# A change to a kernel

A Trainium2 kernel in raw Bass. Each change is traced through the code before it is run; then its result is given, and at the end why.

## The inputs

From the reference program:

~~~python
kernel_name = 'mk_hybrid_d2_jaxref_r8_86ac23'
~~~

The reference program's inputs, by name, type and shape:

~~~text
L0_attn_a_x: float32 [4, 512, 128]
L0_attn_a_Wq: float32 [1024, 128]
L0_attn_a_Wk: float32 [1024, 128]
L0_attn_a_Wv: float32 [1024, 128]
L0_attn_a_Wg: float32 [8, 128]
L0_attn_a_bg: float32 [8]
L0_attn_a_Wo: float32 [128, 1024]
L0_attn_a_qk_gain: float32 []
L0_attn_b_norm1_w: float32 [128]
L0_attn_b_norm2_w: float32 [128]
L0_attn_b_g_wq: float32 [128, 128]
L0_attn_b_g_kv_down: float32 [128, 32]
L0_attn_b_g_k_up: float32 [32, 32]
L0_attn_b_g_v_up: float32 [32, 32]
L0_attn_b_g_wo: float32 [128, 128]
L0_attn_b_l_wq: float32 [128, 128]
L0_attn_b_l_wk: float32 [128, 32]
L0_attn_b_l_wv: float32 [128, 32]
L0_attn_b_l_wo: float32 [128, 128]
L0_ffn_wqkv: float32 [2, 128, 1536]
L0_ffn_q_scale: float32 [2, 64]
L0_ffn_k_scale: float32 [2, 64]
L0_ffn_wo: float32 [2, 512, 128]
L0_ffn_ln_g: float32 [2, 128]
L0_ffn_ln_b: float32 [2, 128]
L0_ffn_w1: float32 [2, 128, 682]
L0_ffn_b1: float32 [2, 682]
L0_ffn_w2: float32 [2, 341, 128]
L0_ffn_b2: float32 [2, 128]
L1_attn_a_Wq: float32 [128, 128]
L1_attn_a_Wk: float32 [128, 128]
L1_attn_a_Wv: float32 [128, 128]
L1_attn_a_Wfc: float32 [128, 128]
L1_attn_b_ln_gamma: float32 [128]
L1_attn_b_ln_beta: float32 [128]
L1_attn_b_q_gamma: float32 [64]
L1_attn_b_k_gamma: float32 [64]
L1_attn_b_w_q: float32 [128, 128]
L1_attn_b_w_k: float32 [128, 128]
L1_attn_b_w_v: float32 [128, 128]
L1_attn_b_w_o: float32 [128, 128]
L1_attn_b_b_o: float32 [128]
L1_ffn_Ws: float32 [8, 128]
L1_ffn_bs: float32 [8]
L1_ffn_W1: float32 [8, 128, 128]
L1_ffn_b1: float32 [8, 128]
L1_ffn_W2: float32 [8, 128, 128]
L1_ffn_b2: float32 [8, 128]
~~~

## The kernel

This version passes the check below. Parts that the changes do not touch are left out, as marked.

~~~python
from contextlib import ExitStack
import numpy as np
import concourse.bass as bass
from concourse import mybir
STAGES = 8
ALU = mybir.AluOpType
ACT = mybir.ActivationFunctionType
F32 = mybir.dt.float32
U32 = mybir.dt.uint32
AX = mybir.AxisListType.X
P = 128
PAIR = 8
NP = 2
NB = 4
S = 512
NT = S // P
D = 128
HA, CH = 8, 64
HEADS = NB * HA
HF, DF = 8, 64
# ... lines 21 to 26 left out
NG, NR, HD = 4, 4, 8
HB = NG * NR
LW = 32
E = 8
TT = NB * NT
# ... lines 32 to 80 left out
WEIGHTS = [("a_qkv", 3072), ("a_wo", 1024), ("a_wg", 8),
# ... lines 82 to 85 left out
           ("c_qkv", 384), ("c_fc", 128),
# ... lines 87 to 89 left out
def program(nc, x_in, w_in, c_in, r_in, out, scratch, c_at):
# ... lines 91 to 93 left out
    with ExitStack() as ctx:
        def sb(name, shape, dt=F32):
            return ctx.enter_context(nc.sbuf_tensor(name, shape, dt))
        Wt, Ct, Rt = sb("weights", [P, w_cols]), sb("consts", [P, c_cols]), sb("rows", [P, r_cols])
        def W(name, a=0, b=None):
            at, w = w_at[name]
            return Wt[:, at + a:at + (w if b is None else b)]
# ... lines 101 to 107 left out
        ps = ctx.enter_context(nc.psum_tensor("ps", [P, 8, 512], F32))
# ... lines 109 to 111 left out
        X = sb("X", [P, TT, D])
        XB = sb("XB", [P, 2 * NT, D])
        Y = sb("Y", [P, TT, D])
        stats = sb("stats", [P, TT, 6])
        mv = sb("mv", [P, TT, 2])
        rstd = sb("rstd", [P, 80])
        xT = sb("xT", [P, S])
        tabs = sb("tabs", [P, 2, 4, NT * DF])
        arena = sb("arena", [P, 24576])
        taken = [0]
        def carve(n):
            at = taken[0]
            taken[0] += n
            assert taken[0] <= 24576, taken
            return arena[:, at:at + n]
# ... lines 127 to 137 left out
        small = sb("small", [P, 6, 16])
# ... lines 139 to 158 left out
        g_ss = sb("g_ss", [P, 2, 16])
        g_small = sb("g_small", [P, 4, 8])
        g_mn, g_ri, g_rs = g_small[:, 0, :], g_small[:, 1, :], g_small[:, 2:4, :]
        g_rstd = sb("g_rstd", [P, 2, NT])
# ... lines 163 to 174 left out
        b_p = carve(2 * 4 * 1280).rearrange("p (z g t) -> p z g t", z=2, g=NG)
        b_vx = carve(2 * NT * P).rearrange("p (k j g d) -> p k j g d", k=2, j=NT, g=NG)
        b_ri = sb("b_ri", [P, NR, NT, NG])
        b_ms, b_rs = sb("b_ms", [P, NT]), sb("b_rs", [P, 84])
        taken[0] = 0
        c_xT = carve(2 * 512).rearrange("p (z t) -> p z t", z=2)
        c_kv = carve(4 * 256).rearrange("p (z n) -> p z n", z=4)
        c_prod = carve(2 * 2048).rearrange("p (z d n) -> p z d n", z=2, d=HD)
        c_mix = carve(2 * 2048).rearrange("p (z n) -> p z n", z=2)
# ... lines 184 to 190 stand in the diff
        m_sq = carve(1024)
        m_qn, m_kn = (carve(512).rearrange("p (j d) -> p j d", j=NT) for _ in range(2))
        m_p = carve(2 * 1024).rearrange("p (z h s) -> p z h s", z=2, h=2)
        m_pT = carve(2 * 1024).rearrange("p (z h j t) -> p z h j t", z=2, h=2, j=NT)
        m_wv = carve(P)
        m_w = carve(2 * P).rearrange("p (h d) -> p h d", h=2)
        m_rs = sb("m_rs", [P, 2, 2])
        m_rn = sb("m_rn", [P, 16])
        taken[0] = 0
# ... lines 200 to 203 left out
        e_back = carve(2048).rearrange("p (i d) -> p i d", i=TT)
        e_ohT = carve(2048)
        e_small = carve(8 * 128).rearrange("p (k i e) -> p k i e", k=8, i=TT)
        e_lg, e_ex, e_pr, e_oh, e_cand, e_tot, e_pre, e_pos = (e_small[:, k] for k in range(8))
        e_m = carve(6 * 16).rearrange("p (k i) -> p k i", k=6)
        e_eo = carve(8)
        e_idx = sb("e_idx", [P, TT], U32)
        names = """lent0 lent1 lent2 lent3 ln_out pow_in pow_out dve_step act_step stage_end
            a_zero a_xT_ps a_xT a_gate_ps a_gate_in a_decay a_gsum a_gamma a_qk a_sq a_ss a_rn a_qn a_kn a_qt a_qT
# ... lines 213 to 219 stand in the diff
        sems = {n: ctx.enter_context(nc.semaphore(n)) for n in own}
        lent = [n for n in own if n[:2] == "a_" or n[:4] == "lent"]
        for stage in ("b_", "c_", "m_"):
            sems.update(zip([n for n in names if n[:2] == stage], [sems[n] for n in lent]))
        s = type("Sems", (), sems)
        batch_go = ctx.enter_context(nc.semaphore("batch_go"))
        batch_done = ctx.enter_context(nc.semaphore("batch_done"))
        batch_seen = ctx.enter_context(nc.semaphore("batch_seen"))
        s_loaded = ctx.enter_context(nc.semaphore("s_loaded"))
# ... lines 229 to 236 left out
        g_names = """zero ln var root4 yt hin pq pk sqq sqk rk rq ss ka qa root qt kt qin kin s ttr exp pt pin
            v vin vx0 vx1 vx2 vx3 pv os ot oin out add sh h2 hnt hnin gate gin val gelu mid b2 down y dve_step pool_step""".split()
        gs = type("GSems", (), {n: ctx.enter_context(nc.semaphore("g_" + n)) for n in g_names})
# ... lines 240 to 259 left out
        def _(pe):
            mm, tr = pe.matmul, pe.transpose
# ... lines 262 to 265 left out
            def linear_attention():
                def turn_x(t):
                    z = (t + 4) // HA
                    pe.wait_ge(gs.ln, z + 1)
                    need(pe, s.a_yT, heads_by(t - 1))
                    for j in range(NT):
                        last = tr(ps[:, 6, j * P:(j + 1) * P], Y[:, NT * z + j, :], ident)
                    last.then_inc(s.a_xT_ps, 1)
                def gates(t):
# ... lines 275 to 277 left out
                    for j in range(NT):
                        last = mm(ps[:, 6, j * HA:(j + 1) * HA], a_xT[:, z % 2, j * P:(j + 1) * P], W("a_wg"),
                                  start=True, stop=True)
                    last.then_inc(s.a_gate_ps, 1)
                def decays(t):
# ... lines 283 to 286 left out
                    for i in range(NT - 1):
                        n, at = 2 * (NT - 1 - i), cross_at(i)
                        to = ps[:, 6, HA * at:HA * (at + n)].rearrange("p (n h) -> p n h", h=HA)
                        mm(to, C("cross"), log(i, n), start=i == 0, stop=True, skip_group_check=True)
                        for j in range(i + 1, NT):
                            k = 2 * (j - i) - 1
                            last = mm(to[:, k:k + 1], C("half0"), log(j, 1), start=False, stop=True,
                                      skip_group_check=True)
                            if j < NT - 1:
                                mm(to[:, k + 1:n], C("ones"), log(j, n - k - 1), start=False, stop=True,
                                   skip_group_check=True)
                    last.then_inc(s.a_gsum, 1)
                def project_qk(n):
# ... lines 300 to 302 left out
                    for c in range(2):
                        for j in range(NT):
                            last = mm(ps[:, c, j * P:(j + 1) * P], a_xT[:, z % 2, j * P:(j + 1) * P],
                                      W("a_qkv", 1024 * c + h * P, 1024 * c + (h + 1) * P), start=True, stop=True)
                    last.then_inc(s.a_qk, 1)
                def project_v(n):
                    z, h = n // HA, n % HA
                    need(pe, s.a_kT, n)
                    for j in range(NT):
                        last = mm(ps[:, 2, j * P:(j + 1) * P], a_xT[:, z % 2, j * P:(j + 1) * P],
                                  W("a_qkv", 2048 + h * P, 2048 + (h + 1) * P), start=True, stop=True)
# ... lines 314 to 326 left out
                def scores(n):
# ... lines 328 to 330 left out
                    for j in range(NT):
                        last = mm(ps[:, 3, j * P:(j + 1) * P], a_qT[:, n % 2, j * P:(j + 1) * P],
# ... lines 333 to 394 left out
            def windows(F):
# ... lines 396 to 481 left out
                def turn_y(g, t):
                    need(pe, gs.os, n0 + tiles_by(t - 2))
                    need(pe, gs.hin, m0 + g)
                    if g < NB:
                        pe.wait_ge(gs.ln, 2 * NB * F + NB + g + 1)
                    else:
                        pe.wait_ge(gs.y, m0 + g - NB + 1)
                    transposes(3, lambda j: Y[:, NT * (g % NB) + j, :]).then_inc(gs.yt, 1)
# ... lines 490 to 542 left out
            def small_heads():
                unit = lambda U: (U // NR, U % NR, U < 16)
                def prepare(k, i):
                    glob = k < NB
                    if i == 0:
                        if glob:
                            pe.wait_ge(gs.ln, 2 * NB + k + 1)
# ... lines 550 to 552 left out
                        transposes(4, lambda j: Y[:, NT * (k % NB) + j, :]).then_inc(s.b_xT_ps, 1)
                    elif i == 2 and glob:
                        pe.wait_ge(s.b_hT, k + 1)
                        need(pe, s.b_kT_in, k)
                        mm(ps[0:32, 5, :], W("b_down"), xT[:, :], start=True, stop=True).then_inc(s.b_lat_ps, 1)
                    elif i == 4:
# ... lines 559 to 562 left out
                        for j in range(NT):
                            t = slice(j * P, (j + 1) * P)
                            mm(ps[:, 4, t], xT[:, t], W("b_gq" if glob else "b_lq"), start=True, stop=True)
                        for j in range(NT):
                            t = slice(j * P, (j + 1) * P)
                            o = ps[:, 5, 64 * j:64 * j + 64]
                            if glob:
                                last = mm(o, b_latT[0:32, t], W("b_up")[0:32, :], start=True, stop=True)
                            else:
                                last = mm(o, xT[:, t], W("b_lkv"), start=True, stop=True)
                        last.then_inc(s.b_kvq, 1)
                    elif i == 12:
                        pe.wait_ge(s.b_rope, k + 1)
                        pe.wait_ge(s.b_qn, k + 1)
                        transposes(4, lambda j: b_qr[:, j, 0:HB, :].rearrange("p h d -> p (h d)"))
                        pe.wait_ge(s.b_kr, k + 1)
                        transposes(5, lambda j: b_kr[:, j].rearrange("p g r d -> p (g r d)")).then_inc(s.b_tps, 1)
                def scores(U, j, gp):
# ... lines 581 to 587 left out
                    for hh in range(2):
                        rows = slice(64 * gp + 32 * hh, 64 * gp + 32 * hh + 32)
                        last = mm(ps[:, 2 * (st % 2) + hh, 0:n], b_kT[rows, k % 2, r, j * P:(j + 1) * P],
                                  b_qT[rows, k % 2, j * P:j * P + n], start=True, stop=True)
                    last.then_inc(s.b_s, 1)
                def values(U, j):
# ... lines 594 to 599 left out
                    for g in range(NG):
                        rows = slice(32 * g, 32 * g + 32)
                        last = mm(ps[rows, 6 + U % 2, j * P:j * P + n], b_vx[:, k % 2, j, g, :],
# ... lines 603 to 605 left out
                def finish(U, j):
# ... lines 607 to 611 left out
                    if U % NR == 1 and 0 <= k < 2 * NB:
# ... lines 613 to 616 left out
                        elif j == 3:
                            pe.wait_ge(s.b_oT_in, k + 1)
                            for i in range(NT):
                                last = mm(ps[:, 7, i * P:(i + 1) * P], b_oT[:, i * P:(i + 1) * P],
                                          W("b_gwo" if k < NB else "b_lwo"), start=True, stop=True)
# ... lines 622 to 626 left out
                    for j in range(NT):
                        if U < 32:
                            scores(U, j, 0)
                            scores(U, j, 1)
                        finish(U, j)
                        if U < 28:
                            prepare(U // NR + 1, NR * (U % NR) + j)
                        if 1 <= U <= 32:
                            values(U - 1, j)
            def head_attention():
# ... lines 637 to 644 stand in the diff
                    need(pe, s.c_shift, u - 1)
                    for d in range(HD):
                        last = mm(ps[:, 2 + u % 2, 0:256], ident, c_prod[:, u % 2, d, :], start=d == 0, stop=d == HD - 1)
                    last.then_inc(s.c_s, 1)
                def turn_x(z):
                    pe.wait_ge(gs.ln, 4 * NB + z + 1)
                    need(pe, s.c_xT, z)
                    transposes(4, lambda j: Y[:, NT * z + j, :]).then_inc(s.c_xT_ps, 1)
                def rows_out(z):
                    pe.wait_ge(s.c_os, NT * z + NT)
                    need(pe, s.c_oT, z)
                    transposes(5, lambda j: c_os[:, z % 2, j, :]).then_inc(s.c_oT_ps, 1)
                    pe.wait_ge(s.c_oT, z + 1)
                    need(pe, s.c_add, z)
                    for j in range(NT):
                        last = mm(ps[:, 6, j * P:(j + 1) * P], c_oT[:, j * P:(j + 1) * P], W("c_fc"),
                                  start=True, stop=True)
                    last.then_inc(s.c_out, 1)
# ... lines 663 to 672 left out
            def full_attention():
                def fold_weights():
                    tr(ps[:, 7, 0:P], W("d_qkv", 2 * P, 3 * P), ident).then_inc(s.m_wv_ps, 1)
                    pe.wait_ge(s.m_wv, 1)
                    for h in range(2):
                        rows = slice(DF * h, DF * h + DF)
                        last = mm(ps[:, 5 + h, 0:P], m_wv[rows, :], W("d_wo")[rows, :], start=True, stop=True)
                    last.then_inc(s.m_w_ps, 1)
                def turn_x(z):
                    pe.wait_ge(gs.ln, 5 * NB + z + 1)
                    need(pe, s.m_vin, 2 * z)
                    transposes(7, lambda j: Y[:, NT * z + j, :]).then_inc(s.m_xT_ps, 1)
                def project_qk(z):
# ... lines 686 to 689 left out
                    for c in range(2):
                        for j in range(NT):
                            last = mm(ps[:, 5 + c, j * P:(j + 1) * P], m_xT[:, z % 2, j * P:(j + 1) * P],
                                      W("d_qkv", 128 * c, 128 * c + 128), start=True, stop=True)
                    last.then_inc(s.m_qk, 1)
                def project_v(z, h):
                    need(pe, s.m_vin, 2 * z + h)
                    for j in range(NT):
                        last = mm(ps[:, 7, j * P:(j + 1) * P], m_xT[:, z % 2, j * P:(j + 1) * P], m_w[:, h, :],
# ... lines 699 to 704 left out
                def scores(n):
# ... lines 706 to 709 left out
                    for h in range(2):
                        rows = slice(DF * h, DF * h + DF)
                        last = mm(ps[:, h, :], m_qT[rows, z % 2, i * P:(i + 1) * P], m_kT[rows, z % 2, :],
# ... lines 713 to 722 left out
                def values(n):
# ... lines 724 to 728 left out
                    for h in range(2):
                        for j in range(NT):
                            last = mm(ps[:, 4, h * P:(h + 1) * P], m_pT[:, n % 2, h, j, :], m_v[:, z % 2, h, j, :],
# ... lines 732 to 752 left out
            def experts(k):
# ... lines 754 to 767 left out
                mm(ps[:, 3, 128:256], C("ones"), oh, start=True, stop=True).then_inc(es.e_rank_ps, 1)
# ... lines 769 to 841 left out
        def _(act):
            steps_done = Count()
            after = chain(act, s.act_step, steps_done)
            copy = lambda o, i: act.activation(o, i, ACT.Copy)
            def linear_attention():
                def keep_x(t):
# ... lines 848 to 850 left out
                    copy(a_xT[:, z % 2, :], ps[:, 6, :]).then_inc(s.a_xT, 1)
                def log_gates(t):
# ... lines 853 to 856 left out
                    act.activation(g, g, ACT.Ln, bias=1.0).then_inc(s.a_decay, 1)
                def decays(t):
# ... lines 859 to 861 left out
                    act.activation(a_dec[:, z % 2], ps[:, 6, 0:96].rearrange("p (n h) -> p n h", h=HA), ACT.Exp,
                                   scale=-1.0).then_inc(s.a_gamma, 1)
                def exps(n):
                    c = 4 * (n % 2)
                    act.wait_ge(s.a_max, n + 1)
                    need(act, s.a_p, n)
                    for j in range(NT):
                        last = act.activation(a_e[:, j, :], a_sc[:, j, :], ACT.Exp, bias=nma[:, c + j:c + j + 1],
                                              scale=-1.0, accum_out=rsa[:, c + j:c + j + 1])
                    last.then_inc(s.a_exp, 1)
# ... lines 872 to 877 left out
                def keep_y(n):
                    act.wait_ge(s.a_y, n + 1)
                    need(act, s.a_wo, n - 1)
                    copy(a_yT[:, n % 2, :], ps[:, 6, :]).then_inc(s.a_yT, 1)
                def keep_q(n):
                    act.wait_ge(s.a_qt, n + 1)
                    need(act, s.a_st, n - 1)
                    copy(a_qT[:, n % 2, :], ps[:, 2, :]).then_inc(s.a_qT, 1)
                def keep_k(n):
                    act.wait_ge(s.a_kt, n + 1)
                    need(act, s.a_st, n - 1)
                    copy(a_kT[:, n % 2, :], ps[:, 2, :]).then_inc(s.a_kT, 1)
                def squares(n):
                    act.wait_ge(s.a_qk, n + 1)
                    need(act, s.a_ss, n)
                    act.activation(a_sq[:, :, 0:P], ps[:, 0:2, :].rearrange("p b (j d) -> p (b j) d", d=P), ACT.Square,
                                   scale=float(P) ** -0.5)\
                        .then_inc(s.a_sq, 1)
                def keep_probs(n):
                    act.wait_ge(s.a_pt, n + 1)
                    need(act, s.a_y, n - 1)
                    copy(a_mt[:, n % 2, :, 0:P], ps[:, 3, :].rearrange("p (j t) -> p j t", j=NT)).then_inc(s.a_pT, 1)
                def keep_values(n):
                    act.wait_ge(s.a_v, n + 1)
                    need(act, s.a_y, n - 3)
                    copy(a_v[:, n % 4], ps[:, 2, :].rearrange("p (j d) -> p j d", j=NT)).then_inc(s.a_vin, 1)
# ... lines 904 to 925 left out
            def windows(F):
# ... lines 927 to 934 left out
                def keep_values(n):
# ... lines 936 to 940 left out
                    copy(g_v[:, j, :], ps[:, 2, :]).then_inc(gs.vin, 1)
                def keep_qk(n):
# ... lines 943 to 945 left out
                    copy(g_qT, ps[:, 6, :].rearrange("p (c t) -> p c t", c=4)).then_inc(gs.qin, 1)
                    act.wait_ge(gs.kt, N + 1)
                    copy(g_kT[:, :, WIN + j * P:WIN + (j + 1) * P], ps[:, 7, :].rearrange("p (c t) -> p c t", c=4))\
                        .then_inc(gs.kin, 1)
                def keep_out(n):
# ... lines 951 to 953 left out
                    copy(g_oT, ps[:, 2, :].rearrange("p (c t) -> p c t", c=4)).then_inc(gs.oin, 1)
                def exps(n, hf):
                    N = n0 + n
                    act.wait_ge(gs.ttr, 2 * N + hf + 1)
                    need(act, gs.pt, 2 * N - 3 + hf)
                    for i in range(4):
                        h = 2 * i + hf
                        last = act.activation(g_p[:, n % 2, 4 * hf + i, :], g_sc[:, 4 * hf + i, :], ACT.Exp, scale=-1.0,
                                              bias=g_mn[:, h:h + 1], accum_out=g_rs[:, n % 2, h:h + 1])
                    last.then_inc(gs.exp, 1)
                def keep_probs(n, hf):
# ... lines 965 to 967 left out
                    copy(g_pT[:, 4 * hf:4 * hf + 4, :], ps[:, 6 + hf, :].rearrange("p (h t) -> p h t", h=4))\
                        .then_inc(gs.pin, 1)
                def keep_h(g):
                    act.wait_ge(gs.yt, m0 + g + 1)
                    need(act, gs.v, NT * (m0 + g - 1))
                    copy(g_hT[0:64, g % 2, :], ps[0:64, 3, :])
                    copy(g_hT[64:128, g % 2, 1:S], ps[64:128, 3, 0:S - 1]).then_inc(gs.hin, 1)
                def keep_hn(g):
# ... lines 976 to 978 left out
                    act.activation(g_hnT, ps[:, 5, :], ACT.Identity, scale=W("f_cols", 8 * l, 8 * l + 1),
                                   bias=W("f_cols", 8 * l + 1, 8 * l + 2)).then_inc(gs.hnin, 1)
                def keep_gate(g, c):
# ... lines 982 to 984 left out
                    bias = W("f_cols", 8 * l + 2 + c, 8 * l + 3 + c)
                    act.activation(g_gb[0:m, c, :], ps[0:m, 4 + c % 2, :], ACT.Identity, bias=bias[0:m, :])\
# ... lines 987 to 992 left out
                for t in range(-4, TILES + 9):
# ... lines 994 to 1004 left out
                    if live(t):
                        exps(t, 0)
# ... lines 1007 to 1011 left out
                    if live(t):
                        exps(t, 1)
# ... lines 1014 to 1017 left out
            def small_heads():
                def finish(U, j):
                    k = (U - 5) // NR
                    if U % NR == 1 and 0 <= k < 2 * NB and j == 2:
                        act.wait_ge(s.b_oT_ps, k + 1)
                        copy(b_oT, ps[:, 7, :]).then_inc(s.b_oT_in, 1)
                def prepare(k, i):
                    glob = k < NB
                    if i == 1:
                        act.wait_ge(s.b_xT_ps, k + 1)
                        act.activation(xT[:, :], ps[:, 4, :], ACT.Copy, scale=W("b_norm", 1 - glob, 2 - glob))\
                            .then_inc(s.b_hT, 1)
                    elif i == 3 and glob:
                        act.wait_ge(s.b_lat_ps, k + 1)
                        copy(b_latT[0:32, :], ps[0:32, 5, :]).then_inc(s.b_lat_in, 1)
                    elif i == 7:
                        act.wait_ge(s.b_ss, k + 1)
                        after(act.activation(b_rs[:, :], b_rs[:, :], ACT.Ln))
                        act.activation(b_rs[:, :], b_rs[:, :], ACT.Exp, scale=-0.5).then_inc(s.b_rn, 1)
                    elif i == 13:
                        act.wait_ge(s.b_tps, k + 1)
                        copy(b_qT[:, k % 2], ps[:, 4, :]).then_inc(s.b_qT_in, 1)
                for i in range(16):
                    prepare(0, i)
                for U in range(34):
                    k, glob = U // NR, U < 16
                    for j in range(NT):
                        if U < 32:
                            for gp in range(2):
                                st = 8 * U + 2 * j + gp
                                act.wait_ge(s.b_s, st + 1)
                                if j == 0 and gp == 0:
                                    need(act, s.b_pv, U - 1)
                                n, at, b = small_width(glob, j), small_at(glob, j), 2 * (st % 2)
                                act.activation(b_p[:, U % 2, 2 * gp:2 * gp + 2, at:at + n], ps[:, b:b + 2, 0:n],
                                               ACT.Exp, scale=float(HD) ** -0.5).then_inc(s.b_exp, 1)
                        finish(U, j)
# ... lines 1055 to 1060 stand in the diff
                    copy(c_kv[:, u % 4, :], ps[:, u % 2, 128:384]).then_inc(s.c_kv, 1)
# ... lines 1062 to 1070 stand in the diff
                    if 0 <= t + 1 < TT:
                        keep_kv(t + 1)
                    if t >= 6 and (t - 6) % NT == 0:
                        z = (t - 6) // NT
# ... lines 1075 to 1082 stand in the diff
                    act.wait_ge(s.m_xT_ps, z + 1)
                    need(act, s.m_v, 2 * z - 2)
                    act.activation(m_xT[:, z % 2, :], ps[:, 7, :], ACT.Identity, scale=W("d_cols", 0, 1),
                                   bias=W("d_cols", 1, 2)).then_inc(s.m_xT, 1)
                def squares(z):
                    act.wait_ge(s.m_qk, z + 1)
                    need(act, s.m_ss, z)
                    act.activation(m_sq.rearrange("p (b n) -> p b n", b=2), ps[:, 5:7, :], ACT.Square)\
                        .then_inc(s.m_sq, 1)
                def keep_values(z, h):
                    act.wait_ge(s.m_v, 2 * z + h + 1)
                    need(act, s.m_pv, NT * (z - 1))
                    copy(m_v[:, z % 2, h], ps[:, 7, :].rearrange("p (j d) -> p j d", j=NT)).then_inc(s.m_vin, 1)
                def keep_q(z):
                    act.wait_ge(s.m_tq, z + 1)
                    need(act, s.m_s, NT * (z - 1))
                    act.activation(m_qT[:, z % 2, :], ps[:, 5, :], ACT.Copy, scale=W("d_cols", 2, 3)).then_inc(s.m_qT, 1)
                def exps(n):
                    c = 2 * (n % 2)
                    act.wait_ge(s.m_max, n + 1)
                    need(act, s.m_tp, n - 1)
                    need(act, s.m_out, n - 1)
                    for h in range(2):
                        last = act.activation(m_p[:, n % 2, h, :], ps[:, h, :], ACT.Exp, bias=nma[:, c + h:c + h + 1],
                                              scale=scale, accum_out=m_rs[:, n % 2, h:h + 1])
                    last.then_inc(s.m_exp, 1)
                def keep_probs(n):
                    act.wait_ge(s.m_tp, n + 1)
                    need(act, s.m_pv, n - 1)
                    copy(m_pT[:, n % 2, 0], ps[:, 2, :].rearrange("p (j t) -> p j t", j=NT)).then_inc(s.m_pT_a, 1)
                act.wait_ge(s.m_wv_ps, 1)
                copy(m_wv, ps[:, 7, 0:P]).then_inc(s.m_wv, 1)
                act.wait_ge(s.m_w_ps, 1)
                copy(m_w, ps[:, 5:7, 0:P]).then_inc(s.m_w, 1)
                for t in range(-4, TT):
                    if rows_at(t):
                        exps(t)
# ... lines 1120 to 1132 left out
            def experts(k):
                for c in range(NB):
                    act.wait_ge(es.e_xT_ps, NB * k + c + 1)
                    copy(e_xT[:, c * 512:(c + 1) * 512], ps[:, c % 2, :]).then_inc(es.e_xT_in, 1)
                act.wait_ge(es.e_shift, k + 1)
                act.activation(e_ex, e_lg, ACT.Exp).then_inc(es.e_expd, 1)
                for c in range(NB):
                    act.wait_ge(es.e_xsT_ps, NB * k + c + 1)
                    copy(e_xT[:, c * 512:(c + 1) * 512], ps[:, c % 2, :]).then_inc(es.e_xsT_in, 1)
                act.wait_ge(es.e_oT_ps, k + 1)
                copy(e_ohT[0:E, :].rearrange("p (b n) -> p b n", b=4), ps[0:E, 4:8, :]).then_inc(es.e_oT_in, 1)
                act.wait_ge(es.e_b2_ps, k + 1)
                copy(e_acc.rearrange("p i d -> p (i d)").rearrange("p (b n) -> p b n", b=4), ps[:, 4:8, :])\
                    .then_inc(es.e_b2_in, 1)
                n = E * NB
                for q in range(n):
# ... lines 1149 to 1152 left out
                    act.activation(e_h[:, q % 2, :], ps[:, 4 + q % 2, :], ACT.Relu, bias=W("e_b1", e, e + 1))\
# ... lines 1154 to 1196 left out
        def _(dve):
            steps_done, asked, stepped, rooted = Count(), Count(), Count(), Count()
# ... lines 1199 to 1202 left out
            tt, ts, stt = dve.tensor_tensor, dve.tensor_scalar, dve.scalar_tensor_tensor
# ... lines 1204 to 1227 left out
            def norm_var(k, twice=False):
# ... lines 1229 to 1233 left out
                if twice:
                    ts(g_rstd[:, k, :], v, 1.0 + EPS5, EPS5 * EPS5, ALU.mult, ALU.add).then_inc(gs.var, 1)
                else:
                    ts(g_rstd[:, k, :], v, EPS5, None, ALU.add).then_inc(gs.var, 1)
                rooted.next()
            def norm_apply(k, dst, src, done):
                dve.wait_ge(gs.root4, rooted.n)
                for j in range(NT):
                    last = ts(dst[:, j, :], src[:, j, :], mv[:, NT * k + j, 0:1], g_rstd[:, k, j:j + 1],
                              ALU.subtract, ALU.mult)
                last.then_inc(done, 1)
            def linear_attention():
# ... lines 1246 to 1263 left out
                def normalise(n):
# ... lines 1265 to 1270 left out
                    tt(a_kn, view(1), wide(a_rn[:, n % 2, 4:8], [P, NT, P], 2), ALU.mult).then_inc(s.a_kn, 1)
# ... lines 1272 to 1287 left out
                def sums(n):
                    r = a_rn[:, n % 2, :]
                    if n == 0:
                        dve.wait_ge(s.a_zero, 1)
                    dve.wait_ge(s.a_sq, n + 1)
                    need(dve, s.a_kn, n - 1)
                    dve.tensor_reduce(r, a_sq, AX, ALU.add).then_inc(s.a_ss, 1)
# ... lines 1295 to 1330 left out
            def windows(F):
                n0, m0 = TILES * F, GROUPS * F
                heads = lambda t: t.rearrange("p (h d) -> p h d", h=HF)
                def norm_out(n):
                    N = n0 + n
                    dve.wait_ge(gs.pv, N + 1)
                    need(dve, gs.ot, N)
                    tt(heads(g_os), heads(ps[:, 3, :]), wide(g_ri, [P, HF, DF], 2), ALU.mult).then_inc(gs.os, 1)
# ... lines 1339 to 1349 left out
                def rope(src, low, tabs_at, l, j, done):
                    table = lambda i: wide(tabs[:, l, i, j * DF:(j + 1) * DF], [P, HF, DF], 1)
                    tt(heads(low[0]), heads(src), table(tabs_at), ALU.mult)
                    tt(heads(low[1]), heads(src), table(tabs_at + 1), ALU.mult).then_inc(done, 1)
# ... lines 1354 to 1361 left out
                def add_out(n):
                    i = n % TT
                    dve.wait_ge(gs.out, n0 + n + 1)
                    tt(Y[:, i, :], Y[:, i, :], ps[:, 2, 0:D], ALU.add).then_inc(gs.add, 1)
                def sums(n):
                    dve.wait_ge(gs.sqk, n0 + n + 1)
                    ss = g_ss[:, n % 2, :]
                    need(dve, gs.ttr, 2 * (n0 + n) - 2)
                    after(dve.tensor_reduce(ss, g_sqr.rearrange("p (h d) -> p h d", h=16), AX, ALU.add), True)
                    ts(ss, ss, 1e-24, None, ALU.max).then_inc(gs.ss, 1)
# ... lines 1372 to 1376 left out
                def mid(g, c):
# ... lines 1378 to 1381 left out
                    bias = W("f_cols", 8 * l + 5 + c, 8 * l + 6 + c)
# ... lines 1383 to 1390 left out
                for t in range(-4, TILES + 9):
# ... lines 1392 to 1414 left out
                    if live(t + 2):
                        rope_q(t + 2)
                        sums(t + 2)
# ... lines 1418 to 1426 left out
                    if live(t - 1):
                        dve.wait_ge(gs.dve_step, stepped.n)
                        norm_out(t - 1)
                dve.wait_ge(gs.y, m0 + GROUPS)
            def small_heads():
                flat = lambda a: a.rearrange("p j h d -> p (j h) d")
                stream = lambda k: Y[:, NT * (k % NB):NT * (k % NB) + NT, :]
                def fresh(z):
                    x = X[:, NT * z:NT * z + NT, :]
                    norm_stats(0, x)
                    norm_var(0)
                    norm_apply(0, stream(z), x, gs.ln)
                def prepare(k, i):
# ... lines 1440 to 1442 left out
                    if i == 0:
                        if glob:
                            dve.wait_ge(gs.ln, 2 * NB + k + 1)
# ... lines 1446 to 1448 left out
                        after(tt(b_sq[:, :, 0:D], y, y, ALU.mult))
                        need(dve, s.b_qn, k)
                        after(dve.tensor_reduce(b_rs[:, 80:84], b_sq[:, :, 0:D], AX, ALU.add))
                        after(ts(b_rs[:, 80:84], b_rs[:, 80:84], 1.0 / D, EPS6, ALU.mult, ALU.add))
                        after(ts(b_ms[:, :], b_rs[:, 80:84], EPS6, None, ALU.mult))
                    elif i == 5:
                        dve.wait_ge(s.b_kvq, k + 1)
                        dve.tensor_copy(b_qk[:, :, 0:HB, :], q.rearrange("p j (h d) -> p j h d", h=HB))
                        after(dve.tensor_copy(b_qk[:, :, HB:20, :], kv[:, :, 0:32].rearrange("p j (h d) -> p j h d", h=NG)))
                        after(tt(b_sq[:, :, :], b_qk.rearrange("p j h d -> p j (h d)"),
                                 b_qk.rearrange("p j h d -> p j (h d)"), ALU.mult))
                    elif i == 6:
# ... lines 1461 to 1463 left out
                        stt(ss, ss, 1.0 / HD, wide(b_ms[:, :], [P, NT, 20], 2), ALU.mult, ALU.add).then_inc(s.b_ss, 1)
                    elif i == 8:
# ... lines 1466 to 1469 left out
                        after(tt(flat(b_qk), flat(b_qk), wide(b_rs[:, 0:80], [P, 80, HD], 2), ALU.mult))
                        tt(b_vx[:, k % 2, :, :, 0:HD], kv[:, :, 32:64].rearrange("p j (h d) -> p j h d", h=NG),
                           b_rs[:, 80:84].unsqueeze(2).unsqueeze(3).broadcast_to([P, NT, NG, HD]), ALU.mult)\
                            .then_inc(s.b_qn, 1)
                    elif i == 9:
# ... lines 1475 to 1477 left out
                        tt(b_t[0], b_qk, cos, ALU.mult)
                        tt(b_t[1], b_qk, sin, ALU.mult).then_inc(s.b_rt, 1)
                    elif i == 11:
                        dve.wait_ge(s.b_rope, k + 1)
                        need(dve, s.b_tps, k)
                        for r in range(NR):
                            ins = dve.tensor_copy(b_kr[:, :, :, r, :], b_qr[:, :, HB:20, :])
                        ins.then_inc(s.b_kr, 1)
                    elif i == 13:
                        dve.wait_ge(s.b_tps, k + 1)
                        for r in range(NR):
                            ins = ts(b_kT[:, k % 2, r, :], ps[:, 5, :], C("rows", r, r + 1), None, ALU.mult)
                        ins.then_inc(s.b_kT_in, 1)
                def mask(U, j):
# ... lines 1492 to 1496 left out
                    tt(v, v, m.unsqueeze(1).broadcast_to([P, NG, n]), ALU.mult).then_inc(s.b_mask_v, 1)
                def finish(U, j):
# ... lines 1499 to 1503 left out
                    if j == 1 and 0 <= V < 32:
# ... lines 1505 to 1511 left out
                        tt(b_os[:, :, :, r, :], o[:, :, :, 0:HD], wide(b_ri[:, r], [P, NT, NG, HD], 3), ALU.mult)\
                            .then_inc(s.b_div, 1)
                    k = (U - 5) // NR
                    if U % NR == 1 and 0 <= k < 2 * NB and j == 3:
                        dve.wait_ge(s.b_out, k + 1)
                        to = stream(k) if k < NB else X[:, NT * (k - NB):NT * (k - NB) + NT, :]
# ... lines 1518 to 1524 left out
                        fresh(1)
                for U in range(34):
                    for j in range(NT):
                        finish(U, j)
                        if U < 32 and j % 2:
                            mask(U, j)
                        if U < 28:
                            prepare(U // NR + 1, NR * (U % NR) + j)
                        if j == 2 and U in (2, 6):
# ... lines 1534 to 1540 stand in the diff
                    need(dve, s.c_s, u - 1)
                    tt(c_prod[:, u % 2].rearrange("p d (h t) -> p d h t", h=HB),
                       heads(ps[:, u % 2, 0:128]).unsqueeze(3).broadcast_to(full),
                       heads(c_kv[:, u % 4, 0:128]).unsqueeze(2).broadcast_to(full), ALU.mult).then_inc(s.c_prod, 1)
                def shift(u):
                    dve.wait_ge(s.c_s, u + 1)
                    need(dve, s.c_mix, u - 1)
                    need(dve, s.c_sum, u - 1)
                    need(dve, s.c_shift, u)
                    sc = ps[:, 2 + u % 2, 0:256].rearrange("p (h t) -> p h t", h=HB)
                    after(dve.tensor_reduce(mxa[:, :], sc, AX, ALU.max))
                    tt(c_e[:, u % 2], sc, wide(mxa[:, :], [P, HB, HB], 2), ALU.subtract).then_inc(s.c_shift, 1)
                def sums(u):
                    r = c_sums[:, u % 2, :]
                    dve.wait_ge(s.c_exp, u + 1)
                    need(dve, s.c_os, u - 1)
                    after(dve.tensor_reduce(r, c_e[:, u % 2], AX, ALU.add))
                    dve.reciprocal(r, r).then_inc(s.c_sum, 1)
                def values(u):
                    z, j = u // NT, u % NT
                    dve.wait_ge(s.c_mix, u + 1)
                    dve.wait_ge(s.c_sum, u + 1)
                    need(dve, s.c_oT_ps, z - 1)
                    red = ps[:, 7, 0:P]
                    need(dve, s.c_os, u)
# ... lines 1566 to 1586 stand in the diff
                        dve.wait_ge(s.c_out, z + 1)
                        tt(x, x, ps[:, 6, :].rearrange("p (j d) -> p j d", j=NT), ALU.add).then_inc(s.c_add, 1)
                dve.wait_ge(s.c_add, NB)
            def full_attention():
                scale = float(DF) ** -0.5
                stream = lambda z: X[:, NT * z:NT * z + NT, :]
                def sums(z):
                    dve.wait_ge(s.m_sq, z + 1)
                    need(dve, s.m_norm, z)
                    after(dve.tensor_reduce(m_rn[:, :], m_sq.rearrange("p (n d) -> p n d", d=DF), AX, ALU.add))
                    ts(m_rn[:, :], m_rn[:, :], 1.0 / DF, 1e-16, ALU.mult, ALU.max).then_inc(s.m_ss, 1)
                def normalise(z):
                    dve.wait_ge(s.m_rn, z + 1)
                    need(dve, s.m_tk, z)
                    for c, dst in enumerate((m_qn, m_kn)):
                        src = ps[:, 5 + c, :].rearrange("p (n d) -> p n d", d=DF)
                        ins = tt(dst.rearrange("p j (h d) -> p (j h) d", d=DF), src,
                                 wide(m_rn[:, 8 * c:8 * c + 8], [P, 8, DF], 2), ALU.mult)
                    ins.then_inc(s.m_norm, 1)
                def keep_k(z):
                    dve.wait_ge(s.m_tk, z + 1)
                    need(dve, s.m_s, NT * (z - 1))
                    ts(m_kT[:, z % 2, :], ps[:, 6, :], W("d_cols", 3, 4), None, ALU.mult).then_inc(s.m_kT, 1)
                def maxima(n):
# ... lines 1611 to 1614 left out
                    ts(nma[:, c:c + 2], mxa[:, c:c + 2], -scale, None, ALU.mult).then_inc(s.m_max, 1)
# ... lines 1616 to 1620 left out
                def add_rows(n):
                    x, r = X[:, n, :], m_rs[:, n % 2, :]
# ... lines 1623 to 1625 left out
                    stt(x, ps[:, 4, 0:P], r[:, 0:1], x, ALU.mult, ALU.add).then_inc(s.m_half, 1)
                    dve.wait_ge(s.m_half, n + 1)
                    stt(x, ps[:, 4, P:2 * P], r[:, 1:2], x, ALU.mult, ALU.add).then_inc(s.m_out, 1)
                for t in range(-6, TT + 1):
# ... lines 1630 to 1635 left out
                    if z < NB and r == 1:
                        norm_apply(0, Y[:, NT * z:NT * z + NT, :], stream(z), gs.ln)
                    z, r = (t + 4) // NT, (t + 4) % NT
                    if 0 <= z < NB and r == 2:
                        sums(z)
# ... lines 1641 to 1649 left out
            def experts(k):
# ... lines 1651 to 1654 left out
                layer_norm(X, e_xl, TT, EPS5).then_inc(es.e_ln, 1)
# ... lines 1656 to 1662 left out
                step(tt(e_pr, e_ex, three(e_m[:, 2]), ALU.mult))
                step(dve.tensor_reduce(e_m[:, 3], e_pr, AX, ALU.max))
                step(tt(e_cand, e_pr, three(e_m[:, 3]), ALU.is_equal))
                step(tt(e_cand, e_cand, wide(C("iota8"), [P, TT, E], 1), ALU.mult))
                step(dve.tensor_reduce(e_m[:, 4], e_cand, AX, ALU.min))
                tt(e_oh, wide(C("iota8"), [P, TT, E], 1), three(e_m[:, 4]), ALU.is_equal)
                tt(e_xl, e_xl, e_m[:, 3].unsqueeze(2).broadcast_to([P, TT, D]), ALU.mult).then_inc(es.e_probs, 1)
# ... lines 1670 to 1681 left out
                step(tt(e_pos, e_pos, e_oh, ALU.mult))
# ... lines 1683 to 1686 left out
                for q in range(n):
# ... lines 1688 to 1691 left out
                    for j in range(NT):
                        i = NT * c + j
                        ins = stt(e_acc[:, i, :], ps[:, 6 + q % 2, j * P:(j + 1) * P], e_oh[:, i, e:e + 1],
                                  e_acc[:, i, :], ALU.mult, ALU.add)
                    ins.then_inc(es.e_acc_in, 1)
                dve.wait_ge(es.e_back_in, 16 * (k + 1))
                tt(X[:, :, :], X[:, :, :], e_back, ALU.add).then_inc(es.e_out, 1)
# ... lines 1699 to 1744 left out
        def _(pool):
            asked, stepped, rooted = Count(), Count(), Count()
# ... lines 1747 to 1753 left out
            def linear_attention():
                def root4():
                    pool.wait_ge(gs.var, rooted.next())
                    pool.tensor_tensor(g_rstd[:, 0, :], g_rstd[:, 0, :], C("neghalf", 0, NT), ALU.pow)\
                        .then_inc(gs.root4, 1)
# ... lines 1759 to 1779 left out
                for t in range(-6, HEADS):
# ... lines 1781 to 1784 left out
                    if begins(t, -6):
                        root4()
                        pool.wait_ge(gs.root4, rooted.n)
            def small_heads():
# ... lines 1789 to 1792 left out
                def root4():
                    pool.wait_ge(gs.var, rooted.next())
                    pool.tensor_tensor(g_rstd[:, 0, :], g_rstd[:, 0, :], C("neghalf", 0, NT), ALU.pow)\
                        .then_inc(gs.root4, 1)
                def prepare(k, i):
# ... lines 1798 to 1803 left out
                    elif i == 2 and k > NB:
                        z = k - NB - 1
                        pool.wait_ge(s.b_add, z + 1)
                        x = X[:, NT * z:NT * z + NT, :]
                        pool.tensor_tensor(x, x, Y[:, NT * z:NT * z + NT, :], ALU.add).then_inc(s.b_xy, 1)
                root4()
                for i in range(16):
                    if i == 7:
                        root4()
                    prepare(0, i)
                for U in range(34):
                    glob = U < 16
                    for j in range(NT):
                        if U < 32 and j % 2 == 0:
# ... lines 1818 to 1821 left out
                            pool.tensor_tensor(v, v, m.unsqueeze(1).broadcast_to([P, NG, n]), ALU.mult)\
# ... lines 1823 to 1825 left out
                        if j == 2 and U in (2, 6):
                            root4()
            def windows(F):
                n0, m0 = TILES * F, GROUPS * F
                halves = lambda t: t.rearrange("p (h a d) -> p h a d", h=HF, a=2)
                heads = lambda t: t.rearrange("p (h d) -> p h d", h=HF)
                def root4(k):
                    pool.wait_ge(gs.var, rooted.next())
                    pool.tensor_tensor(g_rstd[:, k, :], g_rstd[:, k, :], C("neghalf", 0, NT), ALU.pow)\
                        .then_inc(gs.root4, 1)
# ... lines 1836 to 1844 left out
                def roots(n):
# ... lines 1846 to 1849 left out
                    pool.tensor_tensor(heads(g_kr), heads(g_kr),
                                       ss[:, 8:16].unsqueeze(2).broadcast_to([P, HF, DF]), ALU.mult).then_inc(gs.ka, 1)
                    pool.tensor_tensor(ss[:, 0:8], ss[:, 0:8], C("neghalf", 0, 8), ALU.pow).then_inc(gs.root, 1)
                def add_bias(g):
# ... lines 1854 to 1856 left out
                    x, y = X[:, NT * z:NT * z + NT, :], Y[:, NT * z:NT * z + NT, :]
# ... lines 1858 to 1868 left out
                for t in range(-4, TILES + 9):
                    if at_step(t, -4) and t < 12:
                        root4(0)
                    if at_step(t, 7):
                        root4(1)
                    if live(t + 2):
                        turn_pairs(t + 2)
                        roots(t + 2)
                    if at_step(t, 8):
                        add_bias((t - 8) // 4)
            def head_attention():
                def mix(u):
                    pool.wait_ge(s.c_exp, u + 1)
                    need(pool, s.c_os, u - 1)
                    full = [P, HB, HD, HB]
                    vals = c_kv[:, u % 4, 128:256].rearrange("p (t d) -> p d t", t=HB)
# ... lines 1885 to 1892 stand in the diff
                        pool.wait_ge(gs.var, rooted.next())
                        pool.tensor_tensor(g_rstd[:, 0, :], g_rstd[:, 0, :], C("neghalf", 0, NT), ALU.pow)\
                            .then_inc(gs.root4, 1)
            def full_attention():
                for t in range(-6, TT):
                    z, r = (t + 6) // NT, (t + 6) % NT
                    if z < NB and r == 0:
                        pool.wait_ge(gs.var, rooted.next())
                        pool.tensor_tensor(g_rstd[:, 0, :], g_rstd[:, 0, :], C("neghalf", 0, NT), ALU.pow)\
                            .then_inc(gs.root4, 1)
                    if z < NB and r == 2:
                        x = X[:, NT * z:NT * z + NT, :]
                        pool.wait_ge(gs.ln, 5 * NB + z + 1)
# ... lines 1906 to 1957 left out
        def _(sp):
            sp.dma_start(X[:, :, :], x_in.rearrange("b (t p) d -> p (b t) d", p=P)).then_inc(s_x, 16)
# ... lines 1960 to 1971 left out
            def windows(F):
# ... lines 1973 to 1980 left out
                def shift(g):
                    z = NT * (g % NB)
                    sp.wait_ge(gs.add, n0 + NT * g + NT)
                    need(sp, gs.h2, m0 + g)
                    sp.dma_start(g_h[:, :, 0:64], Y[:, z:z + NT, 0:64]).then_inc(gs.sh, 16)
                    sp.dma_start(g_h[1:P, :, 64:128], Y[0:P - 1, z:z + NT, 64:128]).then_inc(gs.sh, 16)
                    sp.dma_start(g_h[0:1, 1:NT, 64:128], Y[P - 1:P, z:z + NT - 1, 64:128]).then_inc(gs.sh, 16)
                sp.wait_ge(gs.zero, F + 1)
                for t in range(-4, TILES + 9):
                    if at_step(t, 5):
                        shift((t - 5) // 4)
# ... lines 1992 to 2023 left out
            sp.dma_start(out.rearrange("b (t p) d -> p (b t) d", p=P), X[:, :, :]).then_inc(s_store, 16)
# ... lines 2025 to 2118 left out
~~~

## The check

Each version is built for the chip and then run in the instruction-level simulator with its race detector on. The run must end, and the outputs must be finite and agree with the reference within bounds. A version can fail by a data race, a semaphore race, a deadlock, NaN or inf, wrong values, a read of memory that it has not written, or a refusal by the build. The simulator fills memory that was never written with NaN and refuses most reads of bytes that still belong to an earlier tile.

## Change 1, to the kernel above

~~~diff
--- before.py
+++ after.py
@@ -184,7 +184,9 @@
         c_e = carve(2 * 256).rearrange("p (z h t) -> p z h t", z=2, h=HB)
         c_os = carve(2 * 512).rearrange("p (z j n) -> p z j n", z=2, j=NT)
         c_oT = carve(512)
+        c_w = carve(384)
         c_sums = sb("c_sums", [P, 2, HB])
+        c_nm = sb("c_nm", [P, NT])
         taken[0] = 0
         m_xT, m_qT, m_kT = (carve(2 * 512).rearrange("p (z t) -> p z t", z=2) for _ in range(3))
         m_v = carve(2 * 1024).rearrange("p (z h j d) -> p z h j d", z=2, h=2, j=NT)
@@ -213,7 +215,7 @@
             a_kt a_kT a_s a_st a_max a_exp a_raw a_sum a_p a_pt a_pT a_cross a_y a_yT a_wo a_add a_v a_vin
             b_zero b_xT_ps b_hT b_lat_ps b_lat_in b_kvq b_ss b_rn b_qn b_rt b_rope b_kr b_tps b_qT_in b_kT_in
             b_s b_exp b_mask_p b_mask_v b_pv b_o_in b_rT b_div b_oT_ps b_oT_in b_out b_add b_xy
-            c_xT_ps c_xT c_qkv c_kv c_prod c_s c_shift c_exp c_sum c_mix c_os c_oT_ps c_oT c_out c_add
+            c_w c_nm c_xT_ps c_xT c_qkv c_kv c_prod c_s c_shift c_exp c_sum c_mix c_os c_oT_ps c_oT c_out c_add
             m_wv_ps m_wv m_w_ps m_w m_xT_ps m_xT m_qk m_sq m_ss m_rn m_norm m_tq m_qT m_tk m_kT m_v m_vin m_xb
             m_s m_max m_exp m_tp m_pT_a m_pT_b m_pv m_half m_out""".split()
         own = [n for n in names if n[:2] not in ("b_", "c_", "m_")]
@@ -637,8 +639,9 @@
                 def project(u):
                     z, j = u // NT, u % NT
                     pe.wait_ge(s.c_xT, z + 1)
+                    pe.wait_ge(s.c_w, 1)
                     need(pe, s.c_prod, u - 1)
-                    mm(ps[:, u % 2, 0:384], c_xT[:, z % 2, j * P:(j + 1) * P], W("c_qkv"), start=True, stop=True)\
+                    mm(ps[:, u % 2, 0:384], c_xT[:, z % 2, j * P:(j + 1) * P], c_w, start=True, stop=True)\
                         .then_inc(s.c_qkv, 1)
                 def sum_products(u):
                     pe.wait_ge(s.c_prod, u + 1)
@@ -1055,6 +1058,12 @@
                         if U < 28:
                             prepare(k + 1, NR * (U % NR) + j)
             def head_attention():
+                def norm_out(z):
+                    act.wait_ge(s.c_nm, z + 1)
+                    for j in range(NT):
+                        last = act.activation(Y[:, NT * z + j, :], X[:, NT * z + j, :], ACT.Identity,
+                                              scale=g_rstd[:, 0, j:j + 1], bias=c_nm[:, j:j + 1])
+                    last.then_inc(gs.ln, 1)
                 def keep_kv(u):
                     act.wait_ge(s.c_qkv, u + 1)
                     need(act, s.c_mix, u - 3)
@@ -1062,9 +1071,15 @@
                 def exps(u):
                     act.wait_ge(s.c_shift, u + 1)
                     act.activation(c_e[:, u % 2], c_e[:, u % 2], ACT.Exp, scale=float(HD) ** -0.5).then_inc(s.c_exp, 1)
-                for t in range(-3, TT + 3):
+                copy(c_w[:, 0:256].rearrange("p (b d h) -> p b d h", b=2, h=HB),
+                     W("c_qkv", 0, 256).rearrange("p (b h d) -> p b d h", b=2, h=HB))
+                copy(c_w[:, 256:384], W("c_qkv", 256, 384)).then_inc(s.c_w, 1)
+                for t in range(-5, TT + 3):
+                    z = (t + 5) // NT
+                    if (t + 5) % NT == 0 and z < NB:
+                        norm_out(z)
                     z = (t + 3) // NT
-                    if (t + 3) % NT == 0 and z < NB:
+                    if (t + 3) % NT == 0 and 0 <= z < NB:
                         act.wait_ge(s.c_xT_ps, z + 1)
                         need(act, s.c_qkv, NT * (z - 1))
                         copy(c_xT[:, z % 2, :], ps[:, 4, :]).then_inc(s.c_xT, 1)
@@ -1075,8 +1090,8 @@
                         act.wait_ge(s.c_oT_ps, z + 1)
                         need(act, s.c_out, z)
                         copy(c_oT, ps[:, 5, :]).then_inc(s.c_oT, 1)
-                    if 0 <= t < TT:
-                        exps(t)
+                    if 0 <= t - 1 < TT:
+                        exps(t - 1)
             def full_attention():
                 scale = float(DF) ** -0.5
                 def keep_x(z):
@@ -1534,7 +1549,7 @@
                             fresh(U // 4 + 2)
                 dve.wait_ge(s.b_add, 2 * NB)
             def head_attention():
-                heads = lambda ap: ap.rearrange("p (h d) -> p d h", h=HB)
+                heads = lambda ap: ap.rearrange("p (d h) -> p d h", h=HB)
                 full = [P, HD, HB, HB]
                 def products(u):
                     dve.wait_ge(s.c_kv, u + 1)
@@ -1566,21 +1581,23 @@
                     after(dve.tensor_reduce(red, c_mix[:, u % 2].rearrange("p (n t) -> p n t", t=HB), AX, ALU.add))
                     tt(c_os[:, z % 2, j, :].rearrange("p (h d) -> p h d", h=HB), red.rearrange("p (h d) -> p h d", h=HB),
                        wide(c_sums[:, u % 2, :], [P, HB, HD], 2), ALU.mult).then_inc(s.c_os, 1)
-                for t in range(-5, TT + 4):
+                for t in range(-6, TT + 4):
                     if 0 <= t < TT:
                         products(t)
                     if 0 <= t - 1 < TT:
-                        sums(t - 1)
+                        shift(t - 1)
                     if 0 <= t - 2 < TT:
                         values(t - 2)
-                    if 0 <= t < TT:
-                        shift(t)
-                    z, r = (t + 5) // NT, (t + 5) % NT
+                    if 0 <= t - 1 < TT:
+                        sums(t - 1)
+                    z, r = (t + 6) // NT, (t + 6) % NT
                     if z < NB and r == 0:
+                        dve.wait_ge(gs.ln, 4 * NB + z)
                         norm_stats(0, X[:, NT * z:NT * z + NT, :])
                         norm_var(0)
                     if z < NB and r == 1:
-                        norm_apply(0, Y[:, NT * z:NT * z + NT, :], X[:, NT * z:NT * z + NT, :], gs.ln)
+                        dve.wait_ge(gs.root4, rooted.n)
+                        stt(c_nm[:, :], mv[:, 0:NT, 0], -1.0, g_rstd[:, 0, :], ALU.mult, ALU.mult).then_inc(s.c_nm, 1)
                     if t >= 7 and (t - 7) % NT == 0:
                         z = (t - 7) // NT
                         x = X[:, NT * z:NT * z + NT, :]
@@ -1885,8 +1902,8 @@
                     pool.tensor_tensor(c_mix[:, u % 2].rearrange("p (h d t) -> p h d t", h=HB, t=HB),
                                        c_e[:, u % 2].unsqueeze(2).broadcast_to(full),
                                        vals.unsqueeze(1).broadcast_to(full), ALU.mult).then_inc(s.c_mix, 1)
-                for t in range(-5, TT + 1):
-                    z, r = (t + 5) // NT, (t + 5) % NT
+                for t in range(-6, TT + 1):
+                    z, r = (t + 6) // NT, (t + 6) % NT
                     if 0 <= t - 1 < TT:
                         mix(t - 1)
                     if z < NB and r == 0:
~~~

### Trace

1. The diff in order.
   - Buffers: `c_w = carve(384)` in the arena, and `c_nm` as a [P, 4] tensor.
   - Names: `c_w` and `c_nm` join the `c_` list, which moves the mapping onto lent semaphores.
   - PE `project`: waits `s.c_w` ≥ 1 and uses `c_w` as its moving operand, in banks 0 and 1.
   - ACT `head_attention`: new `norm_out(z)` writes Y and increments `gs.ln`. Two copies fill `c_w`. The loop starts at -5, the turn guard gains `0 <=`, and `exps(t)` becomes `exps(t - 1)`.
   - DVE: `heads` now reads "(d h)". The order becomes products, shift(t-1), values(t-2), sums(t-1). The norm steps start at -6, with a new wait on `gs.ln`, and `norm_apply` is replaced by an `stt` into `c_nm`.
   - Pool: the loop and its norm offset move from -5 to -6.

2. Space and names. The carves of this stage sum to 1024 + 1024 + 4096 + 4096 + 512 + 1024 + 512 + 384 = 12672, below the asserted 24576. The `c_` list grows from 14 to 16 names. The lent list holds lent0 to lent3 plus the many `a_` names, more than 16, so the zip covers them all. The clearing of lent semaphores between stages is in left-out lines.

3. Is the permuted weight consistent? HB = 16 and HD = 8. `c_w[:, 0:256]`, viewed "(b d h)", receives `W("c_qkv", 0, 256)`, viewed "(b h d)", so column 128b + 16d + h holds the old column 128b + 8h + d. `heads` splits 128 columns as "(d h)", giving [P, 8, 16], the same logical element as before. The value columns 256:384 are copied straight, and `vals` still reads "(t d)". The layout is right.

4. Can PE read `c_w` too early? The first copy carries no increment; the second carries `.then_inc(s.c_w, 1)`. Both run on ACT, whose queue the Trainium skill describes as strict FIFO, and PE waits for that increment before its first `project`. The operands are SBUF fp32 on both sides, which ACT may read and write.

5. Is the new normalisation algebra right? `c_nm` = (mean × -1) × rstd, and `Identity` with scale rstd and bias `c_nm` gives (x - mean) × rstd. The scale and bias are [P, 1] SBUF columns, which the Trainium skill allows as pointer operands. `mv[:, 0:NT, 0]` and `g_rstd[:, 0, :]` are both [P, 4].

6. Reuse of `c_nm` and `g_rstd`. For z, DVE executes `dve.wait_ge(gs.ln, 4 * NB + z)` before `norm_stats` and `norm_var`. At z = 1 that is 17, reached only by the last activation of `norm_out(0)`. So the previous readers have finished before either buffer is rewritten. `rooted.n` pairs with Pool's `root4`, and `c_nm` is incremented after DVE waited for it, so ACT's read of `g_rstd` is ordered through DVE.

7. Can two engines' increments of `gs.ln` be confused? DVE made the earlier ones. ACT's increments follow `c_nm`, hence follow DVE's. The DVE increments of the next stage follow `dve.wait_ge(s.c_add, NB)`. The chain is ordered.

8. Now the loop schedules of ACT and DVE together. `norm_out(z)` stands first in ACT's trip when (t + 5) % 4 == 0, that is t = -5, -1, 3, 7 for z = 0 to 3. DVE's `c_nm` increment stands at r == 1, (t + 6) % 4 == 1, the same t = -5, -1, 3, 7. On DVE it stands after products, shift, values and sums of that trip.

9. First trips. At t = -5, DVE has no products or sums, so `c_nm` reaches 1 after the root; ACT runs `norm_out(0)` and `gs.ln` reaches 17. At t = -2, DVE's wait for 17 passes. At t = -1, DVE again has only the norm work (products would be -1), `c_nm` reaches 2, and ACT runs `norm_out(1)`, then `keep_kv(0)`. The wait for 18 at DVE t = 2 is satisfied. These trips flow.

10. Trips t = 0 to 2. ACT: t = 0 does `keep_kv(1)`; t = 1 turns z = 1, does `keep_kv(2)` and `exps(0)`; t = 2 does `keep_kv(3)` and `exps(1)`. After ACT's trip 2, `c_exp` is 2. DVE: t = 1 does products(1), shift(0), sums(0) with `c_exp` ≥ 1; t = 2 does products(2), shift(1), values(0), sums(1) with `c_exp` ≥ 2. All of these are met by ACT trips that precede t = 3.

11. Trip t = 3, the first `norm_out` with the pipeline live. Question: does DVE reach its `c_nm` increment without ACT's trip 3?
    - ACT begins with `norm_out(2)`: `act.wait_ge(s.c_nm, z + 1)`, needing 3. `c_nm` stands at 2.
    - DVE does products(3) (`c_kv` ≥ 4, given by `keep_kv(3)` at ACT t = 2), shift(2) (`c_s` ≥ 3 from PE) and values(1) (`c_mix` ≥ 2, fed by `exps(1)`), then sums(2).
    - sums(2) has `dve.wait_ge(s.c_exp, u + 1)`, needing 3.
    - The third `c_exp` increment comes only from `exps(2)`. ACT issues it under `if 0 <= t - 1 < TT: exps(t - 1)` at its own t = 3, after `norm_out(2)` in program order.
    - The `stt` that raises `c_nm` to 3 follows sums(2) in DVE program order.
    ACT therefore waits for DVE past sums(2), and DVE waits for ACT past `norm_out(2)`.

12. Could another increment release either side? `c_exp` is incremented only in `exps`, and `c_nm` only in that `stt`. A wait at the head of each in-order stream holds everything behind it. Pool's mix(2) also waits for `c_exp` ≥ 3, and its `root4` for z = 2 is issued at its t = 2, so Pool offers no way out. The cycle does not depend on timing.

13. Weighing. The layout change, the algebra and the buffer reuse close at their lines. The cross wait at t = 3 is certain on every schedule: ACT holds on `c_nm` ≥ 3 and DVE on `c_exp` ≥ 3, each behind the other. No data race or wrong value was found ahead of it, so the forecast is a deadlock in the head-attention stage.

Verdict before the run: it deadlocks (chance of passing: 3 in 100).

### Result

The version deadlocked.

~~~text
DeadlockException: Deadlock detected!
simulate(): machine quiescent with 9 timeline(s) still parked — deadlock:
  Core 0: DVE waits for PL, PL waits for ACT, ACT waits for DVE.
  Core 0: DVE is stuck at I-21442 (EventSemaphore, just before kernel.py:1572): a_decay (Sem115) is 2 and must be >= 3. PL I-24269 (TensorTensor, kernel.py:1928) would add 1, but comes 69 instructions after I-24159, where PL is stuck; 17 more instructions would add to it.
  Core 0: PL is stuck at I-24159 (EventSemaphore, just before kernel.py:1902): a_decay (Sem115) is 2 and must be >= 3. ACT I-16288 (Activation, kernel.py:1073) would add 1, but comes 6 instructions after I-16280, where ACT is stuck; 17 more instructions would add to it.
  Core 0: ACT is stuck at I-16280 (Activation, kernel.py:1064): lent1 (Sem101) is 2 and must be >= 3. DVE I-21447 (TensorScalarPtr, kernel.py:1600) would add 1, but comes 3 instructions after I-21442, where DVE is stuck; 2 more instructions would add to it.
  Core 0: PE is stuck at I-10741 (EventSemaphore, just before kernel.py:650): a_xT (Sem112) is 4 and must be >= 5. DVE I-21450 (TensorTensor, kernel.py:1557) would add 1, but comes 5 instructions after I-21442, where DVE is stuck; 15 more instructions would add to it.
  Core 0: SP is stuck at I-24686 (ISA, kernel.py:1983): batch_done (Sem145) is 0 and must be
~~~

## Trying a fix

Step 11 found this fault: ACT's stop at `lent1` 2 of 3 is `norm_out(2)` on `c_nm`, and `a_decay` 2 of 3 is `c_exp`, holding DVE and Pool. `exps(2)` must precede that wait, so `norm_out` belongs at the trip's end.

~~~diff
--- before.py
+++ after.py
@@ -1076,7 +1076,4 @@
                 copy(c_w[:, 256:384], W("c_qkv", 256, 384)).then_inc(s.c_w, 1)
                 for t in range(-5, TT + 3):
-                    z = (t + 5) // NT
-                    if (t + 5) % NT == 0 and z < NB:
-                        norm_out(z)
                     z = (t + 3) // NT
                     if (t + 3) % NT == 0 and 0 <= z < NB:
@@ -1093,4 +1090,7 @@
                     if 0 <= t - 1 < TT:
                         exps(t - 1)
+                    z = (t + 5) // NT
+                    if (t + 5) % NT == 0 and z < NB:
+                        norm_out(z)
             def full_attention():
                 scale = float(DF) ** -0.5
~~~

At trips 3 and 7 ACT now issues `keep_kv(t + 1)` and `exps(t - 1)` first, so `sums(t - 1)` passes and DVE reaches the `stt`. The old order raised `gs.ln` only after products and shift of a later trip, so PE's unchanged schedule should supply what is needed. No count or space changes. The remaining risk is a fault hidden behind the deadlock, such as `c_w` overlapping arena bytes of an earlier stage whose barrier is in left-out lines. Chance of passing: 86 in 100.

The patched version passed the check.

The run confirms that with `norm_out(z)` last in ACT's trip the check passes; the patched version was not run on a chip. The try's words on PE's schedule rest on left-out lines, since PE's loop for this stage is not printed; only the pass supports them. The patch cures the fault by breaking the cycle. It keeps every part of the change and gives up only issuing the normalisation ahead of that trip's `keep_kv(t + 1)` and `exps(t - 1)`. Raising `c_nm` on DVE before `sums(t - 1)` is another place, by the printed lines; no run tested it.

## Why change 1 failed

The rule comes from the code: each engine meets its waits in program order, so no wait may stand ahead of the increment on which its own release depends. Before the change DVE ran `norm_apply` itself, and ACT had no such wait.

"DVE waits for PL" likely comes from sharing: `m_rn`, tenth in the `m_` list, is lent the same semaphore as `c_exp`, and Pool would raise it in a later stage.

The Trainium skill's page "Debugging Trainium Hangs" lists unsatisfiable semaphore waits as a cause, so a chip would hang too (not run).

The trace in hindsight. Step 11 decided it, and step 12 closed the ways out.

Step 2 is false in "The `c_` list grows from 14 to 16 names". It grows from 15 to 17; the lent list still covers it.

Step 2 leaves the clearing of lent semaphores to omitted lines. Step 4 rests on ACT being strict FIFO for the first, unincremented copy into `c_w`; the patched version keeps those copies and the simulator raised nothing. The pass also leaves the layout and algebra of steps 3 and 5 standing in the simulator.

To carry over. When work moves to another engine inside skewed software-pipelined loops, trace each kind of trip in which the new wait occurs, above all the first one with the other pipeline stages live. Check that the wait does not stand, in its engine's program order, ahead of an increment that its own release needs, directly or through other engines' waits.
